# A change to a kernel

A Trainium2 kernel in raw Bass for eight cores. Each change is traced through the code before it is run; then its result is given, and at the end why.

## The inputs

From the reference program:

~~~python
kernel_name = 'mk_seq_postln_d1_jaxref_1024_7f197d'
~~~

The reference program's inputs, by name, type and shape, before any split over the cores:

~~~text
L0_attn_x: float32 [8, 2048, 1024]
L0_attn_W_qkv: float32 [3072, 1024]
L0_attn_b_qkv: float32 [3072]
L0_attn_W_gate: float32 [1024, 1024]
L0_attn_b_gate: float32 [1024]
L0_ffn_wqkv: float32 [2, 1024, 1536]
L0_ffn_q_scale: float32 [2, 64]
L0_ffn_k_scale: float32 [2, 64]
L0_ffn_wo: float32 [2, 512, 1024]
L0_ffn_ln_g: float32 [2, 1024]
L0_ffn_ln_b: float32 [2, 1024]
L0_ffn_w1: float32 [2, 1024, 5460]
L0_ffn_b1: float32 [2, 5460]
L0_ffn_w2: float32 [2, 2730, 1024]
L0_ffn_b2: float32 [2, 1024]
~~~

## The kernel

This version passes the check below. Parts that the changes do not touch are left out, as marked.

~~~python
import numpy as np
import ml_dtypes
from contextlib import ExitStack
import concourse.bass as bass
import concourse.mybir as mybir
from concourse.alu_op_type import AluOpType as OP
from concourse.bass_utils import run_bass_kernel_spmd
F32 = mybir.dt.float32
BF16 = mybir.dt.bfloat16
FP16 = mybir.dt.float16
AX = mybir.AxisListType
AF = mybir.ActivationFunctionType
BB = ml_dtypes.bfloat16
T, D, DJ = 2048, 1024, 8
NB, BT = 4, 512
XW = 16 + BT
HEADS, DH, INNER = 8, 64, 512
WIN = 512
HID = 2730
NPC = 22
TAIL = HID - 21 * 128
QK_SCALE = 8.0
NSTEP = 8
NSLOT = 5
NLOAD = 19
C_K, C_V, C_G, C_Q = 0, 8, 16, 24
C_L, C_LW = 32, 70
O_B1A, O_B1G, O_B2, O_LG, O_LB, O_KS, O_QS = 0, 22, 44, 52, 60, 68, 69
N_VEC = C_L + 2 * C_LW
SEM_NAMES = (
    "vec_in", "const_in", "x_in0", "x_in0b", "wa_kv0", "wa_q0", "x_in1", "x_in2", "x_in3", "wqkv_in", "wo_in", "tab_in",
    "slot_in0", "slot_in1", "slot_in2", "slot_in3", "slot_in4", "prep",
    "filled",
    "k_sb", "kv", "cum", "carry", "t1", "g_lin", "g_exp", "g_ln", "gate", "gated", "s_sum",
    "l_sq", "l_sum", "l_hi", "l_lo", "l_m2", "l_var", "l_ln", "l_rs", "l_mr", "l_mul", "l_ap", "h_mul", "h_ap", "hn", "halo",
    "x1_st0", "x1_st1", "x1_st2", "x1_st3",
    "z_sq", "ss_ln", "rn", "zn", "rot_a", "rot_b", "roped", "v_sb",
    "s_min", "p_exp", "den", "p_norm", "pt_a", "pt_b", "o_sb", "x2",
    "gelu", "hg", "x3",
    "x1_ld", "y_add", "out_st0", "out_st1", "out_st2", "out_st3",
) + tuple(f"wa_in{m}" for m in range(8))
def weave(main, side, lo=0.0, hi=1.0):
    out, n, k = [], len(main), 0
    for i, p in enumerate(main):
        out.append(p)
        f = ((i + 1) / n - lo) / (hi - lo)
        upto = len(side) if i == n - 1 else max(0, min(len(side), int(round(f * len(side)))))
        out += side[k:upto]
        k = max(k, upto)
    return out
def a0_pieces(b, m0=0, m1=DJ, split=False):
    return [(k, b, m, x) for m in range(m0, m1) for x in "GKVQ"
            for k in (("a0h", "a0") if split else ("a0",))]
def ln_stats(kind, i):
    out = [("lq", kind, i, 0)]
    for j in range(DJ):
        if j + 1 < DJ:
            out.append(("lq", kind, i, j + 1))
        out.append(("lst", kind, i, j))
    return out + [("lch", kind, i)]
def summed(kind, i):
    return kind == "F" and i > 0
def ln_sums(i):
    out = [("lq", "F", i, 0)]
    for j in range(1, DJ):
        out += [("lq", "F", i, j), ("lsum", "F", i, j)]
    return out + [("lhl", "F", i), ("lst", "F", i, 0), ("lst", "F", i, 1)]
def qkv_pieces(n):
    out = []
    for c in range(DJ + 3):
        if 2 <= c < DJ + 2:
            out.append(("zn", n, c - 2))
        if c < DJ:
            out.append(("qk", n, c))
        if c >= 3:
            out.append(("zs", n, c - 3))
        if 1 <= c <= DJ:
            out.append(("ss", n, c - 1))
        if c % 2 == 1 and c < DJ:
            out.append(("v", n, c // 2))
        if c >= 3:
            out.append(("ro", n, c - 3))
    return out
def a0_steps(b, m, x):
    if x == "G":
        return [("ag", b, m, s) for s in range(4)]
    return {"K": [("ak", b, m)], "V": [("dk", b, m, 0), ("dk", b, m, 1)], "Q": [("dq", b, m)]}[x]
def with_steps(pieces):
    out = []
    for p in pieces:
        out.append(p)
        if p[0] == "a0":
            out += a0_steps(*p[1:])
    return out
class FirstSteps:
    def __init__(self):
        self.wait = {"act": [], "dve": []}
        self.held, self.before = [], None
# ... lines 99 to 111 left out
    def needs(self, s):
        k, b, m = s[:3]
        g, last = (b, m), (b, m - 1)
        if k == "ag":
            return [("ag", *g, s[3] - 1)] if 0 < s[3] < 3 else \
                [("ag", *g, 2), ("dq", *last)] if s[3] else [("ag", *last, 3)]
        if k == "ak":
            return [("dk", *last, 0)]
        if k == "dk":
            return [("dk", *g, 0), ("dq", *last)] if s[3] else [("ak", *g), ("dk", *last, 1)]
        return [("dk", *g, 1), ("ag", *last, 3)]
    def give(self, out, s):
        q = self.wait["act" if s[0] in ("ag", "ak") else "dve"]
        if s not in q:
            return
        for d in self.needs(s):
            self.give(out, d)
        q.remove(s)
        if s in self.held:
            self.held.remove(s)
        out.append(s)
    def some(self, out, eng, upto):
        for s in self.wait[eng][:upto]:
            self.give(out, s)
def attn_pieces(n, fill=(), norm=(), then=()):
    out, k, kn = [], 0, 0
    first = FirstSteps()
    def spread(u, share):
        nonlocal k
        at = u + share if u < 16 else 16 + 1.6 * share if u == 16 else 17.6 + 0.4 * share
        upto = int(len(fill) * at / 18 + 1e-6)
        for p in fill[k:upto]:
            first.product(out, p)
        k = max(k, upto)
    for u in range(16 + 2):
# ... lines 147 to 149 left out
            out.append(("sc", n, u))
        spread(u, 0.57)
        first.some(out, "act", 2)
        if 1 <= u <= 16:
            out.append(("tp", n, u - 1, 0))
        if u == 17:
            spread(u, 1.0)
            out.extend(then)
        if u >= 2:
            out.append(("av", n, u - 2))
            if (u - 2) % 4 == 3:
                out.append(("ot", n, (u - 2) // 4))
        first.some(out, "dve", 3)
        upto = len(norm) * min(u, 16) // 16
        out.extend(norm[kn:upto])
        kn = upto
        spread(u, 1.0)
        if 1 <= u <= 16:
            out.append(("tp", n, u - 1, 1))
        first.some(out, "act", 2)
    first.some(out, "act", 99)
    first.some(out, "dve", 99)
    return out
def w1_pieces(n):
    return [("w1", n, c, x) for c in range(NPC - 1) for x in "ga"] + [("w1", n, NPC - 1, "t")]
def w2_pieces(n):
    return [("w2", n, dc, pc) for dc in range(DJ) for pc in range(NPC)]
# ... lines 177 to 179 left out
    w1 = [w1_pieces(n) for n in range(NSTEP)]
    wo = [[("wo", n, m) for m in range(DJ)] for n in range(NSTEP)]
# ... lines 182 to 192 left out
    o += with_steps(weave(q, weave(a0_pieces(3, 0, 2), lap[2], 0.0, 0.4))) + ln_stats("F", 0)
# ... lines 194 to 231 left out
class Prog:
    def __init__(self, nc):
        self.nc = nc
        self.st = ExitStack()
        self.order = build_order()
        self._number()
        self._declare_dram()
        self._alloc()
        self.S = {n: self.st.enter_context(nc.semaphore(n)) for n in SEM_NAMES}
    def _number(self):
        self.F, self.RB, self.SQ, self.LF = {}, {}, {}, {}
        self.LQ, self.LAP, self.HC, self.NAP = {}, {}, {}, {}
        self.AI = {}
        filled = sq = lq = ap = halo = hap = 0
# ... lines 246 to 248 left out
        for p in self.order:
# ... lines 250 to 253 left out
            if k in ("a0h", "v", "wo", "w1", "tp") or (k == "w2" and p[3] == 0) \
                    or (k == "a0" and p[1:] not in self.RB):
                if k == "tp":
                    r = 2
                elif k == "w1" or (k == "wo" and p[1]) or not attn:
                    r = banks[0]
                else:
                    r = next(x for x in banks if x != 2 and x not in opened)
                banks.remove(r)
                banks.append(r)
                if k in ("a0h", "w2"):
                    opened.add(r)
                self.RB[p[:3] if k == "w2" else p[1:] if k in ("a0", "a0h") else p] = r
            if k in ("a0", "lst", "qk", "ss", "zs", "v", "sc", "tp", "av", "wo", "w1") \
                    or (k == "w2" and p[3] == NPC - 1):
                filled += 1
                self.F[p] = filled
            if k == "a0" or (k == "w2" and p[3] == NPC - 1):
                opened.discard(self.RB[p[1:] if k == "a0" else p[:3]])
            if k in ("lq", "qk"):
                self.SQ[p] = sq % 4
                sq += 1
            if k == "lch":
                self.LQ[p[1:]] = lq
                self.LF[p[1:]] = len([1 for x in self.LF if summed(*x)])
                self.LAP[p[1:]] = ap
# ... lines 280 to 300 left out
    def _declare_dram(self):
        nc = self.nc
        def inp(name, shape, dt=F32):
            return nc.dram_tensor(name, shape, dt, kind="ExternalInput").ap()
        self.dx = inp("xT", [NB, 128, DJ * BT])
        self.dwa = inp("wa", [8, 128, 4096])
        self.dwqkv = inp("wqkv_i", [2, 128, 12288])
        self.dwo = inp("wo_i", [2, 128, 4096])
        self.dw1 = inp("w1_i", [2, 11, 128, 4096])
        self.dw2 = inp("w2_i", [2, DJ, 128, NPC * 128])
        self.dvec = inp("vecs", [128, N_VEC])
        self.dtab = inp("rope", [NB, 128, 4 * BT], FP16)
        self.dmask = inp("mask", [128, 256], BF16)
        self.deye = inp("eye", [128, 128], BF16)
        self.dones = inp("onem", [128, 128], BF16)
        self.dbd = inp("bd", [128, 128], BF16)
        self.dsw = inp("sw", [128, 128], FP16)
        self.dout = nc.dram_tensor("outT", [D, T], F32, kind="ExternalOutput").ap()
        self.dx1 = nc.dram_tensor("x1h", [NB, 128, DJ * BT], BF16, kind="Internal").ap()
    def sb(self, name, cols, dtype=BF16):
        return self.st.enter_context(self.nc.sbuf_tensor(name, [128, cols], dtype))
    def _alloc(self):
        self.XT = self.sb("XT", DJ * NB * XW)
        self.WA = self.sb("WA", 8 * 4096)
        self.WQKV = self.sb("WQKV", 12288)
        self.WO = self.sb("WO", 4096)
        self.KT = self.sb("KT", 4 * 2 * BT, FP16)
        self.V = self.sb("V", 8 * BT)
        self.QT = self.sb("QT", 4 * BT, FP16)
        self.OT = self.QT[:].bitcast(BF16)
        self.TAB = self.sb("TAB", 4 * BT, FP16)
        self.SQB = self.sb("SQB", 4 * BT)
        self.RN = self.sb("RN", 2 * BT, F32)
        self.ZN = self.sb("ZN", 2 * BT, FP16)
        self.RA = self.sb("RA", 2 * BT, FP16)
        self.RBT = self.sb("RBT", BT, FP16)
        self.P = self.sb("P", 2 * 1280)
        self.PT = self.sb("PT", 2 * 1280)
        f = self.P[:].bitcast(F32)
        self.SUMS = [f[:, BT * k:BT * (k + 1)] for k in range(2)]
        self.HILO = [[self.PT[:, BT * (2 * s + k):BT * (2 * s + k + 1)] for k in range(2)]
                     for s in range(2)]
        self.MASK = self.sb("MASK", 256)
        self.NM = self.sb("NM", 4, F32)
        self.DEN = self.sb("DEN", 4, F32)
        self.RC = self.sb("RC", 2, F32)
        self.V1 = self.sb("V1", BT, F32)
        self.R = self.sb("R", BT, F32)
# ... lines 349 to 356 left out
        f = self.X1[:].bitcast(F32)
        self.KV, self.CS, self.E = f[:, 0:512], f[:, 512:1024], f[:, 1024:1536]
        self.T1, self.T2 = self.X1[:, 3072:3584], self.X1[:, 3584:4096]
        self.KB, self.GS = self.GT[:, 0:512], self.GT[:, 512:1024]
        self.VEC = self.sb("VEC", N_VEC, F32)
        self.GB = self.sb("GB", 8, F32)
        self.QS = self.sb("QS", 2, F32)
        self.CAR = self.sb("CAR", 8, F32)
        self.CST = self.sb("CST", 4, F32)
        self.ONEM = self.sb("ONEM", 128)
        self.BD = self.sb("BD", 128)
        self.EYE = self.sb("EYE", 128)
        self.SW = self.sb("SW", 128, FP16)
        ps = self.st.enter_context(self.nc.psum_tensor("pR", [128, 3 * 512], F32))
        self.pS = self.st.enter_context(self.nc.psum_tensor("pS", [128, 2048], F32))
        self.pO = self.st.enter_context(self.nc.psum_tensor("pO", [128, 512], F32))
        self.ring = [ps[:, 512 * k:512 * (k + 1)] for k in range(3)]
        self.pT = ps[:, 1024:1536].bitcast(BF16)
        self.XTv = self.XT[:].rearrange("p (j b n) -> p j b n", j=DJ, b=NB)
    def x(self, j, b, shift=0):
        o = (j * NB + b) * XW + 16 - shift
        return self.XT[:, o:o + BT]
    def xs(self, j, b):
        return self.x(j, b, 1 if j >= 4 else 0)
    def xj(self, j0, j1, b, shift=0):
        return self.XTv[:, j0:j1, b, 16 - shift:XW - shift]
    def zbuf(self, t, c):
        return t[:, BT * (c % 2):BT * (c % 2 + 1)]
    def slot(self, i):
        return self.WA[:, 4096 * (i % NSLOT):4096 * (i % NSLOT + 1)]
    def hg(self, c):
        o = 4096 * NSLOT + 512 * c
        return self.WA[:, o:o + 512]
    def sbank(self, k):
        return self.pS[:, 512 * k:512 * (k + 1)]
    def vec(self, l, o):
        c = C_L + C_LW * l + o
        return self.VEC[:, c:c + 1]
    def kt(self, g, slot, lo, hi):
        o = (g * 2 + slot) * BT
        return self.KT[:, o + lo:o + hi]
    def asum(self, b):
        return self.HN if b == 1 else self.SB
    def lsrc(self, kind, i, j):
        if kind == "A":
            return self.asum(i)[:, BT * j:BT * (j + 1)]
        if kind == "F":
            return self.xs(j, i % NB)
        return self.x(j, i)
    @staticmethod
    def window(n, t):
        return (4 - t if n % NB else 0), t + 1
    def pe(self, e):
        S, F = self.S, self.F
        free = [None, None, None]
        halved = None
        n_sc = n_zn = n_ss = n_ro = n_ln = n_ot = 0
        for p in self.order:
            k = p[0]
            if p in self.RB:
                r = self.RB[p]
                if free[r]:
                    e.wait_ge(S[free[r][0]], free[r][1])
                bank = self.ring[r]
            if k in ("a0", "a0h"):
                _, b, m, x = p
                i = self.AI[b, m]
                r = self.RB[p[1:]]
                bank = self.ring[r]
# ... lines 426 to 438 left out
                        e.wait_ge(S["x_in0b"], 16)
                    ins = e.matmul(bank, self.WA[:, w0 + 128 * j:w0 + 128 * (j + 1)], self.x(j, b),
                                   start=(j == 0), stop=(j == DJ - 1))
                if k == "a0h":
                    halved = p[1:]
                else:
                    ins.then_inc(S["filled"], 1)
                    free[r] = ({"K": "k_sb", "V": "kv", "G": "g_lin", "Q": "t1"}[x], i + 1)
            elif k == "lst":
                _, kind, i, j = p
                q = self.LQ[kind, i]
                if j == 0:
                    e.wait_ge(S["const_in"], 80)
                    if n_sc:
                        e.wait_ge(S["p_exp"], 2 * n_sc)
                    if n_zn:
                        e.wait_ge(S["zn"], n_zn)
                        e.wait_ge(S["ss_ln"], n_ss)
                    if q:
                        e.wait_ge(S["l_mr"], q)
                n_ln = q + 1
                if summed(kind, i):
                    e.wait_ge(S["l_lo"] if j else S["l_hi"], 2 * self.LF[kind, i] + 2)
                    for s in range(2):
                        ins = e.matmul(self.sbank(2 + s), self.ONEM[:], self.HILO[s][j],
# ... lines 464 to 472 left out
            elif k == "qk":
                _, n, c = p
                l, b = n // NB, n % NB
                if c == 0:
# ... lines 477 to 487 left out
                    if n_sc:
                        e.wait_ge(S["p_exp"], 2 * n_sc)
                if c == 2 and n_ln:
                    e.wait_ge(S["l_mr"], n_ln)
                if c >= 3:
                    e.wait_ge(S["zn"], 8 * n + c - 2)
                elif n:
                    e.wait_ge(S["zn"], 8 * n)
                for j in range(DJ):
                    o = 1024 * c + 128 * j
# ... lines 498 to 500 left out
            elif k == "ss":
                _, n, c = p
                e.wait_ge(S["z_sq"], 8 * n + c + 1)
                if c == 0:
                    if n_ln:
                        e.wait_ge(S["l_mr"], n_ln)
                if n_ss:
                    e.wait_ge(S["ss_ln"], n_ss)
                q = self.SQ["qk", n, c]
                e.matmul(self.sbank(3), self.BD[:], self.SQB[:, BT * q:BT * (q + 1)],
                         start=True, stop=True).then_inc(S["filled"], 1)
                n_ss += 1
            elif k == "ro":
                n_ro += 1
            elif k == "zs":
                _, n, c = p
                e.wait_ge(S["zn"], 8 * n + c + 1)
                if n_ro:
                    e.wait_ge(S["rot_b"], n_ro)
                if c == 0 and n_ot:
                    e.wait_ge(S["o_sb"], n_ot)
                e.matmul(self.pO[:], self.SW[:], self.zbuf(self.ZN, c),
                         start=True, stop=True).then_inc(S["filled"], 1)
                n_zn += 1
            elif k == "v":
                _, n, t = p
                b = n % NB
                for j in range(DJ):
                    ins = e.matmul(bank, self.xs(j, b)[:, 128 * t:128 * (t + 1)],
                                   self.WQKV[:, 8192 + 512 * j:8192 + 512 * (j + 1)],
                                   start=(j == 0), stop=(j == DJ - 1))
                ins.then_inc(S["filled"], 1)
                free[r] = ("v_sb", 4 * n + t + 1)
            elif k == "sc":
                _, n, u = p
# ... lines 536 to 545 left out
                for hd in range(2):
                    if u == 0:
                        e.wait_ge(S["zn"], 8 * n + 8)
                        if hd:
                            e.wait_ge(S["ss_ln"], 8 * n + 8)
                    if hd and n_ln:
                        e.wait_ge(S["l_mr"], n_ln)
                    if n_sc:
                        e.wait_ge(S["p_exp"], 2 * n_sc - 1 + hd)
                    for m0, o in edges:
                        e.matmul(self.pS[:, 1024 * hd + o:1024 * hd + o + 128], self.EYE[:],
                                 self.MASK[:, m0:m0 + 128], start=True, stop=False)
                if t == 0:
                    e.wait_ge(S["roped"], 8 * n + 2 * g + 2)
                for i, (kslot, lo, hi, o) in enumerate(parts):
                    ends = i == len(parts) - 1 or parts[i + 1][3] // 512 > o // 512
# ... lines 562 to 568 left out
            elif k == "tp":
                _, n, u, hd = p
                U = 16 * n + u
# ... lines 572 to 576 left out
                                      self.EYE[:])
                ins.then_inc(S["filled"], 1)
                free[2] = ("pt_b" if hd else "pt_a", U + 1)
            elif k == "av":
                _, n, u = p
                g, t = u // 4, u % 4
                U = 16 * n + u
                if u < 4:
                    e.wait_ge(S["v_sb"], 4 * n + t + 1)
                if t == 0:
                    if n_ot:
                        e.wait_ge(S["o_sb"], n_ot)
                    e.wait_ge(S["rot_b"], n_ro)
                e.wait_ge(S["pt_a"], U + 1)
                e.wait_ge(S["pt_b"], U + 1)
                before, own = self.window(n, t)
                nch = before + own
                for kc in range(nch):
                    vt = 4 * (1 - n % 2) + t + kc if kc < before else 4 * (n % 2) + kc - before
                    for hd in range(2):
                        o = 1280 * (U % 2) + 128 * (nch * hd + kc)
                        ins = e.matmul(self.pO[64 * hd:64 * hd + 64, 128 * t:128 * (t + 1)],
                                       self.V[:, BT * vt + 64 * (2 * g + hd):
                                              BT * vt + 64 * (2 * g + hd + 1)],
                                       self.PT[:, o:o + 128], start=(kc == 0), stop=(kc == nch - 1))
# ... lines 602 to 604 left out
            elif k == "wo":
                _, n, m = p
                if m == 0:
                    e.wait_ge(S["o_sb"], 4 * n + 4)
                    e.wait_ge(S["wo_in"], 16 * (n // NB + 1))
                for g in range(4):
# ... lines 611 to 646 left out
    def act(self, e):
        S, F = self.S, self.F
# ... lines 649 to 651 left out
        for p in self.order:
            k = p[0]
            if k == "ak":
                _, b, m = p
                i = self.AI[b, m]
                e.wait_ge(S["filled"], F["a0", b, m, "K"])
                if i:
                    e.wait_ge(S["kv"], i)
                e.activation(self.KB, self.ring[self.RB[b, m, "K"]], AF.Identity,
                             bias=self.VEC[:, C_K + m:C_K + m + 1]).then_inc(S["k_sb"], 1)
            elif k == "ag":
                _, b, m, step = p
                i = self.AI[b, m]
                if step == 0:
                    e.wait_ge(S["filled"], F["a0", b, m, "G"])
                    if i:
                        e.wait_ge(S["gate"], i)
# ... lines 669 to 700 left out
            elif k == "lhl":
                _, kind, i = p
                f = self.LF[kind, i]
                e.wait_ge(S["filled"], F["av", i, 15])
                for s in range(2):
                    e.wait_ge(S["l_sum"], 14 * f + 13 + s)
# ... lines 707 to 723 left out
            elif k == "qk":
# ... lines 725 to 729 left out
                e.activation(self.SQB[:, BT * s:BT * (s + 1)], self.sbank(c % 3),
                             AF.Square).then_inc(S["z_sq"], 1)
                sq_user[s] = ("filled", F["ss", n, c])
            elif k == "ss":
# ... lines 734 to 737 left out
                if m >= 2:
                    e.wait_ge(S["zn"], m - 1)
                e.activation(rn, self.sbank(3), AF.Ln, bias=self.CST[:, 2:3]).then_inc(S["ss_ln"], 1)
                e.wait_ge(S["ss_ln"], m + 1)
                e.activation(rn, rn, AF.Exp, scale=-0.5).then_inc(S["rn"], 1)
            elif k == "v":
                _, n, t = p
                vt = 4 * (n % 2) + t
                e.wait_ge(S["filled"], F[p])
                e.copy(self.V[:, BT * vt:BT * (vt + 1)],
                       self.ring[self.RB[p]]).then_inc(S["v_sb"], 1)
            elif k == "sc":
                _, n, u = p
                U = 16 * n + u
                w = 128 * sum(self.window(n, u % 4))
                for hd in range(2):
                    cc = 2 * (U % 2) + hd
                    e.wait_ge(S["s_min"], 2 * U + hd + 1)
                    if hd == 0 and U >= 2:
                        e.wait_ge(S["filled"], F["tp", n, u - 2, 1] if u >= 2 else F["tp", n - 1, u + 14, 1])
                    e.activation(self.P[:, 1280 * (U % 2) + w * hd:1280 * (U % 2) + w * (hd + 1)],
                                 self.pS[:, 1024 * hd:1024 * hd + w], AF.Exp,
                                 bias=self.NM[:, cc:cc + 1], scale=-1.0,
                                 accum_out=self.DEN[:, cc:cc + 1]).then_inc(S["p_exp"], 1)
            elif k == "tp" and p[3] == 1:
                _, n, u, _ = p
                U = 16 * n + u
# ... lines 765 to 768 left out
            elif k == "ot":
                _, n, g = p
                e.wait_ge(S["filled"], F["av", n, 4 * g + 3])
                e.copy(self.OT[:, BT * g:BT * (g + 1)], self.pO[:]).then_inc(S["o_sb"], 1)
            elif k == "w1" and p[3] != "a":
                _, n, c, x = p
# ... lines 775 to 785 left out
    def dve(self, e):
        S, F = self.S, self.F
        halo = 0
        e.wait_ge(S["vec_in"], 16)
        e.tensor_scalar(self.GB[:], self.VEC[:, C_G:C_G + 8], 80.0, None,
                        op0=OP.add).then_inc(S["prep"], 1)
        for l in range(2):
            e.tensor_scalar_mul(self.QS[:, l:l + 1], self.vec(l, O_QS),
# ... lines 794 to 799 left out
        for p in self.order:
            k = p[0]
            if k == "dk" and p[3] == 0:
                _, b, m, _ = p
                i = self.AI[b, m]
                e.wait_ge(S["filled"], F["a0", b, m, "V"])
                e.wait_ge(S["k_sb"], i + 1)
                if i:
                    e.wait_ge(S["cum"], i)
                e.scalar_tensor_tensor(self.KV, self.ring[self.RB[b, m, "V"]],
                                       self.VEC[:, C_V + m:C_V + m + 1], self.KB,
                                       op0=OP.add, op1=OP.mult).then_inc(S["kv"], 1)
            elif k == "dk":
                _, b, m, _ = p
# ... lines 814 to 819 left out
                e.tensor_tensor_scan(self.CS, self.CST[:, 1:2].broadcast_to((128, BT)), self.KV,
                                     self.CAR[:, m:m + 1] if b else 0.0,
                                     op0=OP.mult, op1=OP.add).then_inc(S["cum"], 1)
                e.wait_ge(S["cum"], i + 1)
                e.tensor_copy(self.CAR[:, m:m + 1], self.CS[:, BT - 1:BT]).then_inc(S["carry"], 1)
            elif k == "dq":
                _, b, m = p
                i = self.AI[b, m]
                e.wait_ge(S["filled"], F["a0", b, m, "Q"])
                e.wait_ge(S["cum"], i + 1)
                if i:
                    e.wait_ge(S["gated"], i)
                e.scalar_tensor_tensor(self.T1, self.ring[self.RB[b, m, "Q"]],
                                       self.VEC[:, C_Q + m:C_Q + m + 1], self.CS,
                                       op0=OP.add, op1=OP.mult).then_inc(S["t1"], 1)
            elif k == "lch":
                _, kind, i = p
                q = self.LQ[kind, i]
                e.wait_ge(S["l_m2"], q + 1)
                e.scalar_tensor_tensor(self.V1[:], self.sbank(3), 1e-5, self.V1[:],
                                       op0=OP.add, op1=OP.subtract).then_inc(S["l_var"], 1)
                e.wait_ge(S["l_rs"], q + 1)
                if self.HAP[kind, i]:
# ... lines 843 to 845 left out
                if kind == "F":
                    e.tensor_tensor(self.MRH, self.sbank(2), self.RH,
                                    op=OP.mult).then_inc(S["l_mr"], 1)
                else:
                    e.tensor_tensor(self.MR[:], self.sbank(2), self.R[:],
                                    op=OP.mult).then_inc(S["l_mr"], 1)
            elif k == "lsum":
                _, kind, i, j = p
                f = self.LF[kind, i]
                if j == 1:
                    e.wait_ge(S["filled"], F["tp", i, 15, 1])
                    e.wait_ge(S["x2"], 8 * i + 8)
                if j == 4 and i % NB:
                    e.wait_ge(S["halo"], self.HC["x2", i])
                for s in range(2):
                    def term(j):
                        t = self.SQ["lq", kind, i, j]
                        return self.SQB[:, BT * t:BT * (t + 1)] if s else self.lsrc(kind, i, j)
# ... lines 864 to 867 left out
                    e.tensor_tensor(self.SUMS[s], term(0) if j == 1 else self.SUMS[s], term(j),
                                    op=OP.add).then_inc(S["l_sum"], 1)
            elif k == "lhl":
                _, kind, i = p
                f = self.LF[kind, i]
                for s in range(2):
                    e.wait_ge(S["l_hi"], 2 * f + 1 + s)
                    e.tensor_tensor(self.HILO[s][1], self.SUMS[s], self.HILO[s][0],
                                    op=OP.subtract).then_inc(S["l_lo"], 1)
            elif k == "lap":
                _, b, j = p
# ... lines 879 to 882 left out
                e.tensor_tensor(tmp, self.asum(b)[:, BT * j:BT * (j + 1)], self.R[:],
                                op=OP.mult).then_inc(S["l_mul"], 1)
                e.wait_ge(S["l_mul"], a)
                e.wait_ge(S["l_mr"], self.LQ["A", b] + 1)
                e.tensor_tensor(self.x(j, b), tmp, self.MR[:],
                                op=OP.subtract).then_inc(S["l_ap"], 1)
                if j == DJ - 1 and b < NB - 1:
                    e.wait_ge(S["l_ap"], a)
# ... lines 891 to 893 left out
            elif k == "hn":
# ... lines 895 to 898 left out
                if step == 0:
                    if n == 0:
                        e.wait_ge(S["l_ap"], self.NAP["lap", 1, 7])
                    else:
                        e.wait_ge(S["filled"], F["w1", n - 1, NPC - 1, "t"])
                    e.wait_ge(S["l_rs"], self.LQ["F", n] + 1)
                    e.wait_ge(S["x2"], 8 * n + 8)
                    if j >= 4 and b:
                        e.wait_ge(S["halo"], self.HC["x2", n])
                    e.tensor_tensor(hj, self.xs(j, b), self.RH, op=OP.mult).then_inc(S["h_mul"], 1)
                elif step == 1:
                    e.wait_ge(S["h_mul"], a)
                    e.wait_ge(S["l_mr"], self.LQ["F", n] + 1)
                    e.tensor_tensor(hj, hj, self.MRH, op=OP.subtract).then_inc(S["h_ap"], 1)
                else:
                    e.wait_ge(S["h_ap"], a)
                    e.tensor_scalar(hj, hj, self.vec(l, O_LG + j), self.vec(l, O_LB + j),
                                    op0=OP.mult, op1=OP.add).then_inc(S["hn"], 1)
            elif k == "zn":
                _, n, c = p
                l, m = n // NB, 8 * n + c
                e.wait_ge(S["rn"], m + 1)
                zn, ra = self.zbuf(self.ZN, c), self.zbuf(self.RA, c)
                if m >= 2:
                    e.wait_ge(S["roped"], m - 1)
                scale = self.vec(l, O_KS) if c % 2 == 0 else self.QS[:, l:l + 1]
                e.scalar_tensor_tensor(zn, self.sbank(c % 3), scale,
                                       self.RN[:, BT * (c % 2):BT * (c % 2 + 1)],
                                       op0=OP.mult, op1=OP.mult).then_inc(S["zn"], 1)
                e.wait_ge(S["zn"], m + 1)
                if c == 0:
                    e.wait_ge(S["tab_in"], 16 * (n + 1))
                o = BT * (2 if c % 2 == 0 else 0)
                e.tensor_tensor(ra, zn, self.TAB[:, o:o + BT],
                                op=OP.mult).then_inc(S["rot_a"], 1)
            elif k == "ro":
                _, n, c = p
                m = 8 * n + c
                g = c // 2
                o = BT * (3 if c % 2 == 0 else 1)
                e.wait_ge(S["filled"], F["zs", n, c])
                if m:
                    e.wait_ge(S["roped"], m)
                e.tensor_tensor(self.RBT[:], self.pO[:], self.TAB[:, o:o + BT],
                                op=OP.mult).then_inc(S["rot_b"], 1)
                e.wait_ge(S["rot_a"], m + 1)
                e.wait_ge(S["rot_b"], m + 1)
                dst = self.kt(g, n % 2, 0, BT) if c % 2 == 0 else self.QT[:, BT * g:BT * (g + 1)]
                e.tensor_tensor(dst, self.zbuf(self.RA, c), self.RBT[:], op=OP.add).then_inc(S["roped"], 1)
            elif k == "sc":
                _, n, u = p
                U = 16 * n + u
                w = 128 * sum(self.window(n, u % 4))
                for hd in range(2):
                    cc = 2 * (U % 2) + hd
                    if hd == 0:
                        e.wait_ge(S["filled"], F[p])
                    if hd == 0 and U >= 2:
                        e.wait_ge(S["p_exp"], 2 * U - 2)
                    e.tensor_reduce(self.NM[:, cc:cc + 1], self.pS[:, 1024 * hd:1024 * hd + w],
                                    axis=AX.X, op=OP.min).then_inc(S["s_min"], 1)
            elif k == "nm":
                _, n, u = p
                U = 16 * n + u
# ... lines 963 to 969 left out
                for hd in range(2):
                    o = 1280 * (U % 2) + w * hd
                    e.tensor_scalar(self.P[:, o:o + w], self.P[:, o:o + w], self.RC[:, hd:hd + 1],
                                    None, op0=OP.mult).then_inc(S["p_norm"], 1)
            elif k == "tp" and p[3] == 0:
                _, n, u, _ = p
                U = 16 * n + u
# ... lines 977 to 980 left out
            elif k == "wo":
# ... lines 982 to 994 left out
                e.tensor_tensor(self.x(m, b), self.ring[self.RB[p]], self.x(m, b),
                                op=OP.add).then_inc(S["x2"], 1)
            elif k == "hal":
                _, n = p
                b = n % NB
                e.wait_ge(S["halo"], halo)
                if b < NB - 1:
                    e.wait_ge(S["filled"], max(F["qk", n + 1, 7], F["v", n + 1, 3]))
                    e.wait_ge(S["x2"], 8 * n + 8)
                    e.tensor_copy(self.XTv[:, 4:8, b + 1, 15:16],
# ... lines 1005 to 1012 left out
            elif k == "w1" and p[3] != "g":
# ... lines 1014 to 1019 left out
                e.scalar_tensor_tensor(self.hg(c)[0:wd, :], self.ring[self.RB[p]][0:wd, :],
                                       self.vec(n // NB, O_B1A + c)[0:wd, :],
                                       self.GT[0:wd, g0:g0 + BT],
                                       op0=OP.add, op1=OP.mult).then_inc(S["hg"], 1)
            elif k == "w2" and p[3] == NPC - 1:
                _, n, dc, _ = p
# ... lines 1026 to 1034 left out
                e.scalar_tensor_tensor(xt, self.ring[self.RB[p[:3]]], self.vec(n // NB, O_B2 + dc), xt,
                                       op0=OP.add, op1=OP.add).then_inc(S["x3"], 1)
            elif k == "yadd":
                _, b, h = p
# ... lines 1039 to 1044 left out
                e.tensor_tensor(xv, xv, self.X1[:, 2048 * h:2048 * (h + 1)].rearrange(
                    "p (j n) -> p j n", j=4), op=OP.add).then_inc(S["y_add"], 1)
            elif k == "yap":
                _, b, j = p
                a = self.NAP[p]
                u = 2 * b + j // 4
                for jj in ((0, 1) if j == 0 else (j + 1,) if j + 1 < DJ else ()):
                    e.wait_ge(S["l_ap"], a - 1)
                    e.tensor_tensor(self.TMP[:, BT * (jj % 2):BT * (jj % 2 + 1)], self.x(jj, b),
                                    self.R[:], op=OP.mult).then_inc(S["l_mul"], 1)
                e.wait_ge(S["l_mul"], a)
                e.wait_ge(S["l_mr"], self.LQ["Y", b] + 1)
                if u:
                    e.wait_ge(S[f"out_st{j % 4}"], 16 * u)
                e.tensor_tensor(self.OB[:, BT * (j % 4):BT * (j % 4 + 1)],
                                self.TMP[:, BT * (j % 2):BT * (j % 2 + 1)], self.MR[:],
                                op=OP.subtract).then_inc(S["l_ap"], 1)
    def pool(self, e):
        S, F = self.S, self.F
        def x_load(b):
            e.dma_start(out=self.xj(0, DJ, b),
                        in_=self.dx[b].rearrange("p (j n) -> p j n", j=DJ)).then_inc(S[f"x_in{b}"], 16)
        def wqkv_load(l):
            for c in range(3):
                e.dma_start(out=self.WQKV[:, 4096 * c:4096 * (c + 1)],
                            in_=self.dwqkv[l][:, 4096 * c:4096 * (c + 1)]).then_inc(S["wqkv_in"], 16)
        def slot_load(i):
            n, q = i // NLOAD, i % NLOAD
            l, sem = n // NB, S[f"slot_in{i % NSLOT}"]
            if q < 11:
                w = 4096 if q < 10 else 3072
                e.dma_start(out=self.slot(i)[:, 0:w], in_=self.dw1[l, q][:, 0:w]).then_inc(sem, 16)
            else:
                e.dma_start(out=self.slot(i)[:, 0:128 * NPC],
                            in_=self.dw2[l, q - 11]).then_inc(sem, 16)
        def wa_load(m, lo, hi, sem):
            e.dma_start(out=self.WA[:, 4096 * m + lo:4096 * m + hi],
                        in_=self.dwa[m][:, lo:hi]).then_inc(S[sem], 16)
# ... lines 1083 to 1096 left out
        for p in self.order:
            k = p[0]
            if k == "dq":
# ... lines 1100 to 1103 left out
                if i:
                    e.wait_ge(S["s_sum"], i)
                e.tensor_tensor(self.T2, self.T1, self.GS, op=OP.mult).then_inc(S["gated"], 1)
                e.wait_ge(S["gated"], i + 1)
                if b > 1:
                    e.wait_ge(S["l_ap"], self.NAP["lap", 2 * b - 4, m])
                e.tensor_tensor(self.asum(b)[:, BT * m:BT * (m + 1)], self.T2, self.x(m, b),
                                op=OP.add).then_inc(S["s_sum"], 1)
                if b == NB - 1 and m < NSLOT:
                    e.wait_ge(S["filled"], F["a0", b, m, "Q"])
                    slot_load(m)
            elif k == "w1" and ((p[2] % 2 == 1 and p[3] == "a") or p[3] == "t"):
# ... lines 1116 to 1119 left out
            elif k == "w2" and p[3] == NPC - 1:
                if p[1] == 2 and p[2] == 0:
                    e.wait_ge(S["filled"], F["wo", 3, 7])
                    e.dma_start(out=self.WO[:], in_=self.dwo[1]).then_inc(S["wo_in"], 16)
                e.wait_ge(S["filled"], F[p])
                i = NLOAD * p[1] + 11 + p[2] + NSLOT
                if i < NLOAD * NSTEP:
                    slot_load(i)
            elif k == "sc" and p[1] == 3 and p[2] == 0:
                e.wait_ge(S["filled"], max(F["qk", 3, 7], F["v", 3, 3]))
                wqkv_load(1)
    def sp(self, e):
        S = self.S
        def x1_load(b):
            e.dma_start(out=self.X1[:], in_=self.dx1[b]).then_inc(S["x1_ld"], 16)
        e.dma_start(out=self.VEC[:], in_=self.dvec).then_inc(S["vec_in"], 16)
        e.dma_start(out=self.ONEM[:], in_=self.dones).then_inc(S["const_in"], 16)
        e.dma_start(out=self.BD[:], in_=self.dbd).then_inc(S["const_in"], 16)
        e.dma_start(out=self.EYE[:], in_=self.deye).then_inc(S["const_in"], 16)
        e.dma_start(out=self.SW[:], in_=self.dsw).then_inc(S["const_in"], 16)
        e.dma_start(out=self.MASK[:], in_=self.dmask).then_inc(S["const_in"], 16)
        e.dma_start(out=self.TAB[:], in_=self.dtab[0]).then_inc(S["tab_in"], 16)
        for p in self.order:
            k = p[0]
            if k == "lap" and p[2] == DJ - 1:
                b = p[1]
                e.wait_ge(S["l_ap"], self.NAP[p])
                e.dma_start(out=self.dx1[b].rearrange("p (j n) -> p j n", j=DJ),
                            in_=self.xj(0, DJ, b)).then_inc(S[f"x1_st{b}"], 16)
            elif k == "ro" and p[2] == 7 and p[1] + 1 < NSTEP:
                n = p[1] + 1
                e.wait_ge(S["roped"], 8 * n)
                e.dma_start(out=self.TAB[:], in_=self.dtab[n % NB]).then_inc(S["tab_in"], 16)
            elif k == "w1" and p[1] >= NB and p[2] == 0 and p[3] == "g":
                b = p[1] - NB
                e.wait_ge(S[f"x1_st{b}"], 16)
                if b == 0:
                    e.wait_ge(S["s_sum"], 32)
                else:
                    e.wait_ge(S["y_add"], 2 * b)
                x1_load(b)
            elif k == "yap":
# ... lines 1162 to 1169 left out
    def build(self):
        with self.nc.Block() as blk:
            blk.sync(self.sp)
            blk.gpsimd(self.pool)
            blk.tensor(self.pe)
            blk.vector(self.dve)
            blk.scalar(self.act)
        self.st.close()
def make_consts():
    c = {}
    q, k = np.arange(128)[:, None], np.arange(128)[None, :]
    bad = np.concatenate([k < q, k > q], axis=1)
    c["mask"] = np.where(bad, 1e30, 0.0).astype(np.float32).astype(BB)
    c["eye"] = np.eye(128, dtype=np.float32).astype(BB)
    c["onem"] = np.full((128, 128), 1.0 / D, np.float32).astype(BB)
    a = np.arange(128)
    c["bd"] = (a[:, None] // 64 == a[None, :] // 64).astype(np.float32).astype(BB)
    swap = (a // 64) * 64 + (a % 64 + 32) % 64
    c["sw"] = (a[:, None] == swap[None, :]).astype(np.float16)
    half = np.arange(0, DH, 2, dtype=np.float64)
    inv_freq = 1.0 / 10000.0 ** (half / DH)
    tt = np.arange(T, dtype=np.float64)
    freqs = np.concatenate([tt[:, None] * inv_freq[None, :]] * 2, axis=1)
    base = (half + 0.4 * DH) / (1.4 * DH)
    power = (tt - T // 2) / (WIN // 2)
    scale = np.concatenate([base[None, :] ** power[:, None]] * 2, axis=1)
    sgn = np.where(np.arange(DH) < 32, -1.0, 1.0)
    cs, sn = np.cos(freqs), np.sin(freqs) * sgn
    tabs = np.stack([cs * scale, sn * scale, cs / scale, sn / scale])
    tabs = np.concatenate([tabs, tabs], axis=2).transpose(2, 0, 1)
    c["rope"] = np.ascontiguousarray(
        tabs.reshape(128, 4, NB, BT).transpose(2, 0, 1, 3).reshape(NB, 128, 4 * BT)).astype(np.float16)
    return c
def build_and_run(in_maps):
    nc = bass.Bass("TRN2", target_bir_lowering=False, dynamic_dma_scratch_size=8192)
    Prog(nc).build()
    return run_bass_kernel_spmd(nc, in_maps, core_ids=list(range(len(in_maps))))
def make_in_maps(L0_attn_x, L0_attn_W_qkv, L0_attn_b_qkv, L0_attn_W_gate, L0_attn_b_gate,
# ... lines 1208 to 1220 left out
    wo = np.ascontiguousarray(
        np.asarray(L0_ffn_wo).reshape(2, 4, 128, D).transpose(0, 2, 1, 3).reshape(2, 128, 4096))
    w1 = np.asarray(L0_ffn_w1).reshape(2, DJ, 128, 2 * HID).transpose(0, 2, 1, 3)
# ... lines 1224 to 1239 left out
    for l in range(2):
# ... lines 1241 to 1248 left out
        v[:, O_KS] = np.tile(np.asarray(L0_ffn_k_scale)[l], 2)
        v[:, O_QS] = np.tile(np.asarray(L0_ffn_q_scale)[l], 2)
# ... lines 1251 to 1255 left out
def kernel(**inputs):
    in_maps = make_in_maps(**inputs)
    res = build_and_run(in_maps)
    return np.stack([np.asarray(r["outT"]).T for r in res.results])
~~~

## The check

Each version is built for the chip and then run in the instruction-level simulator with its race detector on. The run must end, and the outputs must be finite and agree with the reference within bounds. A version can fail by a data race, a semaphore race, a deadlock, NaN or inf, wrong values, a read of memory that it has not written, or a refusal by the build. The simulator fills memory that was never written with NaN and refuses most reads of bytes that still belong to an earlier tile.

## Change 1, to the kernel above

~~~diff
--- before.py
+++ after.py
@@ -34,7 +34,7 @@
     "k_sb", "kv", "cum", "carry", "t1", "g_lin", "g_exp", "g_ln", "gate", "gated", "s_sum",
     "l_sq", "l_sum", "l_hi", "l_lo", "l_m2", "l_var", "l_ln", "l_rs", "l_mr", "l_mul", "l_ap", "h_mul", "h_ap", "hn", "halo",
     "x1_st0", "x1_st1", "x1_st2", "x1_st3",
-    "z_sq", "ss_ln", "rn", "zn", "rot_a", "rot_b", "roped", "v_sb",
+    "z_sq", "ss_ln", "rn", "zn", "zs_in0", "zs_in1", "rot_a", "rot_b", "roped", "v_sb",
     "s_min", "p_exp", "den", "p_norm", "pt_a", "pt_b", "o_sb", "x2",
     "gelu", "hg", "x3",
     "x1_ld", "y_add", "out_st0", "out_st1", "out_st2", "out_st3",
@@ -67,19 +67,17 @@
     return out + [("lhl", "F", i), ("lst", "F", i, 0), ("lst", "F", i, 1)]
 def qkv_pieces(n):
     out = []
-    for c in range(DJ + 3):
-        if 2 <= c < DJ + 2:
+    for c in range(DJ + 2):
+        if 4 <= c:
+            out.append(("ro", n, c - 4))
+        if 2 <= c:
             out.append(("zn", n, c - 2))
         if c < DJ:
             out.append(("qk", n, c))
-        if c >= 3:
-            out.append(("zs", n, c - 3))
         if 1 <= c <= DJ:
             out.append(("ss", n, c - 1))
         if c % 2 == 1 and c < DJ:
             out.append(("v", n, c // 2))
-        if c >= 3:
-            out.append(("ro", n, c - 3))
     return out
 def a0_steps(b, m, x):
     if x == "G":
@@ -159,6 +157,8 @@
             out.append(("av", n, u - 2))
             if (u - 2) % 4 == 3:
                 out.append(("ot", n, (u - 2) // 4))
+        if 1 <= u <= 2:
+            out.append(("ro", n, 5 + u))
         first.some(out, "dve", 3)
         upto = len(norm) * min(u, 16) // 16
         out.extend(norm[kn:upto])
@@ -264,7 +264,7 @@
                 if k in ("a0h", "w2"):
                     opened.add(r)
                 self.RB[p[:3] if k == "w2" else p[1:] if k in ("a0", "a0h") else p] = r
-            if k in ("a0", "lst", "qk", "ss", "zs", "v", "sc", "tp", "av", "wo", "w1") \
+            if k in ("a0", "lst", "qk", "ss", "v", "sc", "tp", "av", "wo", "w1") \
                     or (k == "w2" and p[3] == NPC - 1):
                 filled += 1
                 self.F[p] = filled
@@ -314,7 +314,6 @@
         self.deye = inp("eye", [128, 128], BF16)
         self.dones = inp("onem", [128, 128], BF16)
         self.dbd = inp("bd", [128, 128], BF16)
-        self.dsw = inp("sw", [128, 128], FP16)
         self.dout = nc.dram_tensor("outT", [D, T], F32, kind="ExternalOutput").ap()
         self.dx1 = nc.dram_tensor("x1h", [NB, 128, DJ * BT], BF16, kind="Internal").ap()
     def sb(self, name, cols, dtype=BF16):
@@ -333,7 +332,7 @@
         self.RN = self.sb("RN", 2 * BT, F32)
         self.ZN = self.sb("ZN", 2 * BT, FP16)
         self.RA = self.sb("RA", 2 * BT, FP16)
-        self.RBT = self.sb("RBT", BT, FP16)
+        self.ZS = self.sb("ZS", 2 * BT, FP16)
         self.P = self.sb("P", 2 * 1280)
         self.PT = self.sb("PT", 2 * 1280)
         f = self.P[:].bitcast(F32)
@@ -366,7 +365,6 @@
         self.ONEM = self.sb("ONEM", 128)
         self.BD = self.sb("BD", 128)
         self.EYE = self.sb("EYE", 128)
-        self.SW = self.sb("SW", 128, FP16)
         ps = self.st.enter_context(self.nc.psum_tensor("pR", [128, 3 * 512], F32))
         self.pS = self.st.enter_context(self.nc.psum_tensor("pS", [128, 2048], F32))
         self.pO = self.st.enter_context(self.nc.psum_tensor("pO", [128, 512], F32))
@@ -410,7 +408,7 @@
         S, F = self.S, self.F
         free = [None, None, None]
         halved = None
-        n_sc = n_zn = n_ss = n_ro = n_ln = n_ot = 0
+        n_sc = n_zn = n_ss = n_ln = n_ot = 0
         for p in self.order:
             k = p[0]
             if p in self.RB:
@@ -448,7 +446,7 @@
                 _, kind, i, j = p
                 q = self.LQ[kind, i]
                 if j == 0:
-                    e.wait_ge(S["const_in"], 80)
+                    e.wait_ge(S["const_in"], 64)
                     if n_sc:
                         e.wait_ge(S["p_exp"], 2 * n_sc)
                     if n_zn:
@@ -510,17 +508,7 @@
                 e.matmul(self.sbank(3), self.BD[:], self.SQB[:, BT * q:BT * (q + 1)],
                          start=True, stop=True).then_inc(S["filled"], 1)
                 n_ss += 1
-            elif k == "ro":
-                n_ro += 1
-            elif k == "zs":
-                _, n, c = p
-                e.wait_ge(S["zn"], 8 * n + c + 1)
-                if n_ro:
-                    e.wait_ge(S["rot_b"], n_ro)
-                if c == 0 and n_ot:
-                    e.wait_ge(S["o_sb"], n_ot)
-                e.matmul(self.pO[:], self.SW[:], self.zbuf(self.ZN, c),
-                         start=True, stop=True).then_inc(S["filled"], 1)
+            elif k == "zn":
                 n_zn += 1
             elif k == "v":
                 _, n, t = p
@@ -586,7 +574,6 @@
                 if t == 0:
                     if n_ot:
                         e.wait_ge(S["o_sb"], n_ot)
-                    e.wait_ge(S["rot_b"], n_ro)
                 e.wait_ge(S["pt_a"], U + 1)
                 e.wait_ge(S["pt_b"], U + 1)
                 before, own = self.window(n, t)
@@ -921,6 +908,7 @@
                 zn, ra = self.zbuf(self.ZN, c), self.zbuf(self.RA, c)
                 if m >= 2:
                     e.wait_ge(S["roped"], m - 1)
+                    e.wait_ge(S[f"zs_in{m % 2}"], 64 * (m // 2))
                 scale = self.vec(l, O_KS) if c % 2 == 0 else self.QS[:, l:l + 1]
                 e.scalar_tensor_tensor(zn, self.sbank(c % 3), scale,
                                        self.RN[:, BT * (c % 2):BT * (c % 2 + 1)],
@@ -936,15 +924,14 @@
                 m = 8 * n + c
                 g = c // 2
                 o = BT * (3 if c % 2 == 0 else 1)
-                e.wait_ge(S["filled"], F["zs", n, c])
-                if m:
-                    e.wait_ge(S["roped"], m)
-                e.tensor_tensor(self.RBT[:], self.pO[:], self.TAB[:, o:o + BT],
+                e.wait_ge(S[f"zs_in{m % 2}"], 64 * (m // 2 + 1))
+                zs = self.zbuf(self.ZS, c)
+                e.tensor_tensor(zs, zs, self.TAB[:, o:o + BT],
                                 op=OP.mult).then_inc(S["rot_b"], 1)
                 e.wait_ge(S["rot_a"], m + 1)
                 e.wait_ge(S["rot_b"], m + 1)
                 dst = self.kt(g, n % 2, 0, BT) if c % 2 == 0 else self.QT[:, BT * g:BT * (g + 1)]
-                e.tensor_tensor(dst, self.zbuf(self.RA, c), self.RBT[:], op=OP.add).then_inc(S["roped"], 1)
+                e.tensor_tensor(dst, self.zbuf(self.RA, c), zs, op=OP.add).then_inc(S["roped"], 1)
             elif k == "sc":
                 _, n, u = p
                 U = 16 * n + u
@@ -1136,7 +1123,6 @@
         e.dma_start(out=self.ONEM[:], in_=self.dones).then_inc(S["const_in"], 16)
         e.dma_start(out=self.BD[:], in_=self.dbd).then_inc(S["const_in"], 16)
         e.dma_start(out=self.EYE[:], in_=self.deye).then_inc(S["const_in"], 16)
-        e.dma_start(out=self.SW[:], in_=self.dsw).then_inc(S["const_in"], 16)
         e.dma_start(out=self.MASK[:], in_=self.dmask).then_inc(S["const_in"], 16)
         e.dma_start(out=self.TAB[:], in_=self.dtab[0]).then_inc(S["tab_in"], 16)
         for p in self.order:
@@ -1146,6 +1132,16 @@
                 e.wait_ge(S["l_ap"], self.NAP[p])
                 e.dma_start(out=self.dx1[b].rearrange("p (j n) -> p j n", j=DJ),
                             in_=self.xj(0, DJ, b)).then_inc(S[f"x1_st{b}"], 16)
+            elif k == "zn":
+                _, n, c = p
+                m = 8 * n + c
+                e.wait_ge(S["zn"], m + 1)
+                if m >= 2:
+                    e.wait_ge(S["roped"], m - 1)
+                zn, zs = self.zbuf(self.ZN, c), self.zbuf(self.ZS, c)
+                for q in range(4):
+                    e.dma_start(out=zs[32 * q:32 * q + 32, :],
+                                in_=zn[32 * (q ^ 1):32 * (q ^ 1) + 32, :]).then_inc(S[f"zs_in{m % 2}"], 16)
             elif k == "ro" and p[2] == 7 and p[1] + 1 < NSTEP:
                 n = p[1] + 1
                 e.wait_ge(S["roped"], 8 * n)
@@ -1184,8 +1180,6 @@
     c["onem"] = np.full((128, 128), 1.0 / D, np.float32).astype(BB)
     a = np.arange(128)
     c["bd"] = (a[:, None] // 64 == a[None, :] // 64).astype(np.float32).astype(BB)
-    swap = (a // 64) * 64 + (a % 64 + 32) % 64
-    c["sw"] = (a[:, None] == swap[None, :]).astype(np.float16)
     half = np.arange(0, DH, 2, dtype=np.float64)
     inv_freq = 1.0 / 10000.0 ** (half / DH)
     tt = np.arange(T, dtype=np.float64)
~~~

### Trace

1. The diff in order:
   - SEM_NAMES: adds "zs_in0" and "zs_in1".
   - `qkv_pieces`: 10 trips, no "zs", and "ro" c-4 comes first in each trip.
   - `attn_pieces`: "ro" 5+u at u=1 and u=2.
   - `_number`: "zs" no longer counts in `filled`.
   - `dsw`, `SW` and the host's "sw" go; `RBT` becomes `ZS` (2 x 512 fp16).
   - PE: the swap matmul into pO, `n_ro` and the `rot_b` waits go; `n_zn` counts "zn" pieces; `const_in` 80 becomes 64.
   - DVE zn: an added `zs_in` wait.
   - DVE ro: reads and writes ZS.
   - SP: one SW load fewer, and four SBUF-to-SBUF DMAs per "zn".

2. Is every "ro" piece still issued once, in order? In `qkv_pieces`, trips 4..9 give ro 0..5. In `attn_pieces`, u=1 gives 6 and u=2 gives 7. "zn" c-2 for trips 2..9 gives 0..7. All eight are present and ascending, so `roped` still counts m.

3. Does the DMA perform the same permutation? The old matrix had `c["sw"]` with a == swap[b], so out[b] = zn[swap(b)], with swap exchanging the 32-row halves of each 64. The DMA writes rows 32q from rows 32(q^1): 0..31 from 32..63, 32..63 from 0..31, 64..95 from 96..127, 96..127 from 64..95. It is the same map. Both sides are fp16, and a product with a 0/1 matrix loses nothing, so the values carried are equal. Partitions are in dim 0 on both sides, there is no cast, and the SP queue may issue a plain copy.

4. Can `zs_in` be met by mixed increments? The Trainium skill's DMA page warns that two DMAs in flight on one semaphore can fill each other's count below the full total.
   - m=0 puts four DMAs of 16 on zs_in0, and ro 0 waits for 64*(0+1)=64, the whole sum.
   - m=2 adds to zs_in0 only after SP sees `zn` >= 3.
   - zn 2 itself waited for zs_in0 >= 64*(2//2)=64, so no partial total overlaps.
   - m=3 on zs_in1 waits for 64 likewise.
   - m=35 waits for 64*17=1088 before its write and 64*18=1152 at its ro.
   - m=63 ends at 64*32=2048 on zs_in1.

   Each wait asks for the full total of all groups issued so far on its parity, and the next group cannot start before it.

5. ZN reuse. zn m overwrites the half that m-2 used. Its readers were the `rot_a` multiply and the DMA.
   - `e.wait_ge(S["roped"], m - 1)` means ro m-2 finished, and ro m-2 waited for `rot_a` m-1.
   - The added `zs_in` wait covers the DMA read.
   - SP's read follows `e.wait_ge(S["zn"], m + 1)`.

   Both sides are closed. RA is closed by the same `roped` wait.

6. ZS reuse. DMA m writes the half that ro m-2 read and wrote in place. SP waits for `roped` >= m-1, which is the completion of ro m-2's add. The first two DMAs write fresh halves. On DVE the in-place multiply raises `rot_b`, and `e.wait_ge(S["rot_b"], m + 1)` precedes the add. The removed `roped` m wait protected the single RBT, which no longer exists. Every ZS byte is written by one of the four quarter DMAs before ro reads it. Operands are fp16 in SBUF and all start at partition 0.

7. Is there a cycle among DVE, SP and ACT? In trip c, ro c-4 stands before zn c-2.
   - Trip 4: ro 0 waits for DMA 0, issued after zn 0 of trip 2. Then zn 2 needs `roped` >= 1, which ro 0 just gave.
   - Trip 9: ro 5, then zn 7 needing `roped` 8n+6, that is ro 5.
   - SP zn 7 needs `roped` 8n+6: satisfied. In attention, ro 6 and ro 7 need DMAs 6 and 7, which need only `roped` up to 8n+6.
   - Next step, zn 0 needs `roped` 8n+7, given by ro 6 at u=1; its place after attention is set in build_order, which is left out, though `sc` at u=0 waits for `zn` 8n+8 of its own step.

   SP's other waits (`l_ap`, `x1_st`, `s_sum`, `y_add`) name work from earlier pieces as far as the printed lines go, so an SP stall delays but does not close a loop.

8. Late ro 6 and 7 against the scores. PE waits at t==0 for `roped` 8n+2g+2: u=0 needs 8n+2, u=4 needs 8n+4, u=8 needs 8n+6, u=12 needs 8n+8. Ro 6 and 7 write KT and QT of g=3 only, first read at u=12. They sit at u=1 and u=2, far ahead.

9. The lost `filled` wait on zs also ordered ro after earlier PE reads. Are KT and QT still safe? KT slot n%2 was read by the scores of step n-1. DVE, strict FIFO by the Trainium skill, has already passed `e.wait_ge(S["filled"], F[p])` for those "sc" pieces. QT shares bytes with OT, read by "wo" of n-1. DVE's x2 add reads each wo result; its wait is in lines left out, but it needs that group filled. In addition ro m follows zn, rn and ss, and ss waited through PE. Moving ro later keeps these reads in front. OT g=3 is written by "ot" after av 15, long after ro 7's QT write is consumed.

10. pO now holds only "av" output. "av" at t==0 still waits for `o_sb` n_ot, so the previous evacuation precedes it; the dropped `rot_b` wait guarded a read that is gone.

11. PE counters. `lst` waits for `zn` n_zn, now counted at "zn" pieces: 8 per step, all within qkv trips 2..9. DVE reaches each earlier in the same order, so the wait is attainable, and it covers the zn reads of sbank listed before it. `qk` at c=3 needs `zn` 8n+1, from trip 2. For constants, ONEM, BD, EYE and MASK give 4*16=64, equal to the new wait.

12. TAB. SP reloads at ro 7 after `roped` 8(n+1) for the step just finished; that covers every rot_a and rot_b read. zn 0 of the next step waits for `tab_in`.

13. Space grows by 1024 - 256 = 768 bytes per partition; part of `_alloc` is left out, so the total cannot be formed. Whether a left-out line names RBT, "zs" or another `const_in` count is not shown.

14. Weighing: the riskiest new access is the DMA reading ZN and writing ZS beside DVE. `e.wait_ge(S[f"zs_in{m % 2}"], 64 * (m // 2))` closes the read side and SP's `roped` m-1 wait closes the write side. No fault was found in the printed lines; residual doubt is the space and unseen order lines. The forecast is that it passes.

Verdict before the run: it passes the check (chance of passing: 84 in 100).

### Result

The version passed the check. It also gave the right result on a Trainium2 chip.

## Why change 1 passed

A near version failed with a semaphore race:

~~~text
SemaphoreRace: DVE (I-13990) waits for semaphore $153 zs_in >= 64, which can be met by SP (I-55) (incremented it to 16), SP (I-56) (incremented it to 32), SP (I-57) (incremented it to 48), SP (I-58) (incremented it to 64) and also by SP (I-60) (incremented it to 80), SP (I-61) (incremented it to 96), SP (I-62) (incremented it to 112), SP (I-63) (incremented it to 128): on hardware the wait may pass after either.
~~~

From that version to this one:

~~~diff
--- before.py
+++ after.py
@@ -35,5 +35,5 @@
     "l_sq", "l_sum", "l_hi", "l_lo", "l_m2", "l_var", "l_ln", "l_rs", "l_mr", "l_mul", "l_ap", "h_mul", "h_ap", "hn", "halo",
     "x1_st0", "x1_st1", "x1_st2", "x1_st3",
-    "z_sq", "ss_ln", "rn", "zn", "zs_in", "rot_a", "rot_b", "roped", "v_sb",
+    "z_sq", "ss_ln", "rn", "zn", "zs_in0", "zs_in1", "rot_a", "rot_b", "roped", "v_sb",
     "s_min", "p_exp", "den", "p_norm", "pt_a", "pt_b", "o_sb", "x2",
     "gelu", "hg", "x3",
@@ -909,5 +909,5 @@
                 if m >= 2:
                     e.wait_ge(S["roped"], m - 1)
-                    e.wait_ge(S["zs_in"], 64 * (m - 1))
+                    e.wait_ge(S[f"zs_in{m % 2}"], 64 * (m // 2))
                 scale = self.vec(l, O_KS) if c % 2 == 0 else self.QS[:, l:l + 1]
                 e.scalar_tensor_tensor(zn, self.sbank(c % 3), scale,
@@ -925,5 +925,5 @@
                 g = c // 2
                 o = BT * (3 if c % 2 == 0 else 1)
-                e.wait_ge(S["zs_in"], 64 * (m + 1))
+                e.wait_ge(S[f"zs_in{m % 2}"], 64 * (m // 2 + 1))
                 zs = self.zbuf(self.ZS, c)
                 e.tensor_tensor(zs, zs, self.TAB[:, o:o + BT],
@@ -1142,5 +1142,5 @@
                 for q in range(4):
                     e.dma_start(out=zs[32 * q:32 * q + 32, :],
-                                in_=zn[32 * (q ^ 1):32 * (q ^ 1) + 32, :]).then_inc(S["zs_in"], 16)
+                                in_=zn[32 * (q ^ 1):32 * (q ^ 1) + 32, :]).then_inc(S[f"zs_in{m % 2}"], 16)
             elif k == "ro" and p[2] == 7 and p[1] + 1 < NSTEP:
                 n = p[1] + 1
~~~

It holds because each parity of `m` has its own semaphore and each wait asks for the complete total of that parity's groups. The place most likely to break is the group of four DMAs for piece `m`, issued while group `m-1` may still be in flight. In the near version both groups counted on one `zs_in`. Its message shows the wait `>= 64` reachable by I-55 to I-58 (16 to 64) and also by I-60 to I-63 (80 to 128): the first two groups could fill each other's count.

Here zs_in0 gets 64 from piece 0, and piece 2 adds to it only after SP passes `e.wait_ge(S["zn"], m + 1)`. `zn` 2 is written only after DVE passes `e.wait_ge(S[f"zs_in{m % 2}"], 64 * (m // 2))`, which is 64. So a group on one semaphore starts only after its predecessor there has landed in full.

The rule comes from the message and from the skill's DMA page: two DMAs in flight on one semaphore can satisfy a wait meant for one. ZS reuse is closed by SP's `roped` wait of `m - 1`, the DMA's read of ZN by the `zs_in` wait above, and the `rot_a` read of ZN by DVE's `roped` wait of `m - 1`.

The trace in hindsight. The forecast was right. Step 4 decided it, and its numbers recount: 64 at m=2, 1088 and 1152 at m=35, 2048 at the end.

Step 8 holds: the place of ro 6 and ro 7 at u=1 and u=2 gives no order by itself, but the `roped` wait at t==0 that the step quotes, 8n+8 for u=12, does.

Step 9 leans on the left-out "wo" wait, and step 7 on `build_order`. Step 13 left space and other unseen lines open; the build and the pass settle those for the check, and the chip run gave the right result.

To carry over. When a matmul is replaced by groups of DMAs that overlap between iterations, check that each increment a wait does not count is ordered after that wait or after the increments it counts. One semaphore for each in-flight buffer, whose next group waits for the previous one's full count, gives that order.
